# A change to a kernel

A Trainium2 kernel in raw Bass for eight cores. Each change is traced through the code before it is run; then its result is given, and at the end why.

## The inputs

From the reference program:

~~~python
kernel_name = 'mk_prb_d2_jaxref_r8_879a21'
~~~

The reference program's inputs, by name, type and shape, before any split over the cores:

~~~text
L0_attn_inputs: float32 [4, 512, 512]
L0_attn_conv_w: float32 [3, 512, 384]
L0_attn_conv_b: float32 [384]
L0_attn_wq: float32 [128, 16, 64]
L0_attn_bq: float32 [16, 64]
L0_attn_wk: float32 [128, 16, 64]
L0_attn_bk: float32 [16, 64]
L0_attn_wv: float32 [128, 16, 64]
L0_attn_bv: float32 [16, 64]
L0_attn_wo: float32 [16, 64, 128]
L0_attn_bo: float32 [128]
L0_attn_proj_w: float32 [128, 512]
L0_attn_proj_b: float32 [512]
L0_ffn_W_base: float32 [512, 512]
L0_ffn_b_base: float32 [512]
L0_ffn_W_router: float32 [8, 512]
L0_ffn_A_stack: float32 [8, 16, 512]
L0_ffn_B_stack: float32 [8, 512, 16]
L1_attn_wq: float32 [512, 512]
L1_attn_bq: float32 [512]
L1_attn_wk: float32 [512, 512]
L1_attn_bk: float32 [512]
L1_attn_wv: float32 [512, 512]
L1_attn_bv: float32 [512]
L1_attn_wl: float32 [512, 512]
L1_attn_bl: float32 [512]
L1_ffn_qweight_gu: uint32 [64, 2752]
L1_ffn_qzeros_gu: uint32 [4, 344]
L1_ffn_scales_gu: float32 [4, 2752]
L1_ffn_g_idx_gu: int32 [512]
L1_ffn_qweight_down: uint32 [172, 512]
L1_ffn_qzeros_down: uint32 [10, 64]
L1_ffn_scales_down: float32 [10, 512]
L1_ffn_g_idx_down: int32 [1376]
~~~

## The kernel

This version passes the check below. Parts that the changes do not touch are left out, as marked.

~~~python
import math
from contextlib import ExitStack
import concourse.bass as bass
from concourse import mybir
F32 = mybir.dt.float32
BF16 = mybir.dt.bfloat16
U32 = mybir.dt.uint32
U16 = mybir.dt.uint16
U8 = mybir.dt.uint8
I32 = mybir.dt.int32
ALU = mybir.AluOpType
ACT = mybir.ActivationFunctionType
AX_X = mybir.AxisListType.X
P = 128
CORES = 8
BATCH, SEQ, D = 4, 512, 512
L = BATCH * SEQ // CORES
HALVES = SEQ // L
NT = L // P
KD = D // P
EPS = 1e-5
TAPS = 3
# ... lines 23 to 26 left out
HG = 4
# ... lines 28 to 30 left out
ORDER = tuple((hg, b) for first in range(0, NHG - 2) for hg, b in ((first, 0), (first, 1))) + tuple((hg, b) for b in range(NBLK) for hg in range(NHG - 2, NHG))
# ... lines 32 to 50 left out
H1, DH1 = 32, 16
N_W1 = 3 * KD * D
STAGE = 92 * 1024
KEYS_AT = 32768 + 4096 + 4096 + 16384
QPARTS = (0, 0, 0, 1, 1, 2)
KPARTS = (0, 1, 2, 0, 1, 0)
KS = len(QPARTS) * DH1
HPT = P // DH1
NQ = D // P
NQK = 2 * NQ
TPG = 4
NG = P // TPG
NCH = NT
HB = NG // 2
OB = 4
OA = NG // OB
INTER = 1376
FT = -(-INTER // P)
NPACK = 8
G_GU, G_D = D // P, INTER // P
GU_COLS = 2 * FT * P
GU_ROW = GU_COLS + GU_COLS // NPACK
D_ROW = D + D // NPACK
N_INDEX = KD + FT
C_SHIFT, C_LOW, C_ONES, C_GROUP, C_WRAPPED, N_CONTROL = N_INDEX, N_INDEX + 1, N_INDEX + 2, N_INDEX + 3, N_INDEX + 4, N_INDEX + 5
B_CONV, B_Q, B_K, B_V, B_O, B_Q1, B_K1 = 0, 3, 11, 19, 27, 28, 32
N_BF = 36
def spread(ap, n):
    return ap.unsqueeze(2).broadcast_to([ap.shape[0], ap.shape[1], n])
def by_place(ap):
    return ap.rearrange("p (c q g) -> p c q g", q=TPG, g=NG)
def by_token(ap):
    return ap.rearrange("p (c g q) -> p c q g", q=TPG, g=NG)
def carrier_of(nc, ctx, name):
    s = ctx.enter_context(nc.semaphore(name))
    return lambda eng: eng.sem_inc(s, 1)
SIZE = {F32: 4, BF16: 2, U32: 4, I32: 4}
SBUF_FIRST = 16512
class Sbuf:
    def __init__(self, nc):
        self.nc, self.next = nc, SBUF_FIRST
    def __call__(self, name, shape, dt, offset):
        return self.nc.alloc_sbuf_tensor_at(name, shape, dt, offset=offset)
    def bytes_of(self, shape, dt):
        return -(-math.prod(shape[1:]) * SIZE[dt] // 32) * 32
    def small(self, name, shape, dt=F32):
        t = self(name, shape, dt, self.next)
        self.next += self.bytes_of(shape, dt)
        return t
    def room(self, size):
        first = self.next
        self.next += size
        return first
    def row(self, offset, shapes):
        made = []
        for name, shape, dt in shapes:
            made.append(self(name, shape, dt, offset))
            offset += self.bytes_of(shape, dt)
        return made
def layer0(nc, ctx, at, ps, x, w_conv_in, w_rest_in, bias_f, proj_b, base_b, ident, ident_bf, causal, iota8,
           w1_in, gu_packed_in, gu_table, gu_zeros, index_rows, d_packed_in, d_table, index_in, keep):
    x1, idf, w_conv, xin, w1, gu, idx, w1_loaded, w, dpk, sh, bf = (keep[n] for n in "x1 idf w_conv xin w1 gu idx w1_loaded w_rest dpk sh bf".split())
    def sem(name):
        return ctx.enter_context(nc.semaphore(name))
    sb = at.small
    pk, zt = at.row(at.stage + KEYS_AT, (("pk", [P, KD, GU_COLS // 4], U32), ("zt", [P, 2, GU_COLS // 4], U32)))
    xT, conv, kh, prob, probT, qh, vh, a, har, hT, brow = at.row(at.stage, (
        ("xT", [P, KD, LC], F32), ("conv", [P, 3, L], F32), ("kh", [P, NPAIR, 2, L], F32), ("prob", [P, 3, HG * P], F32),
        ("probT", [P, 2, HG * P], F32), ("qh", [P, NPAIR, L], F32), ("vh", [P, NBLK, H0 * DH0], F32), ("a", [P, L], F32),
        ("har", [P, NT, AR], F32), ("hT", [P, L], F32), ("brow", [P, D], F32)))
    o, brow2, neg = at.row(at.stage + KEYS_AT + 6 * GU_COLS, (("o", [P, NPAIR, L], F32), ("brow2", [P, D], F32), ("neg", [P, HG * P], BF16)))
    tab, = at.row(at.stage + 4 * (KD * LC + 3 * L + 2 * NPAIR * L), (("tab", [P, GU_COLS // 2], F32),))
    ir, near, same, chosen = at.row(at.stage + 4 * (KD * LC + 3 * L + 2 * NPAIR * L + 3 * HG * P + 2 * HG * P + NPAIR * L), (
        ("ir", [P, P], I32), ("near", [P, P], F32), ("same", [P, P], F32), ("chosen", [P, P], F32)))
    idb = sb("idb", [P, P], BF16)
    io8 = sb("io8", [P, NT * NE])
# ... lines 127 to 130 left out
    sums = sb("sums", [P, 3, HG])
# ... lines 132 to 137 left out
    rmx = sb("rmx", [P, NT])
    rp = sb("rp", [P, NT, NE])
    rs = sb("rs", [P, NT])
    top = sb("top", [P, NT, 8])
    topi = sb("topi", [P, NT, 8], U32)
    topf = sb("topf", [P, NT, 8])
    wsel = sb("wsel", [P, NT, 2])
    eq = sb("eq", [P, 2, NT, NE])
    comb = sb("comb", [P, NT, NE])
    MM, SC, PT, AV, BASE = 0, 2, 4, 5, 6
    CONV = (MM, MM + 1, BASE)
    XT = SC
# ... lines 150 to 177 left out
    SELECTED = 2
    GROUPS = ((0, 512), (512, 1024), (1024, GU_COLS // 2))
    CHOICE = ((XT, XT + 1, XT + 2, XT + 3), (MM, MM + 1, BASE, BASE + 1), (XT, XT + 1, XT + 2, XT + 3))
# ... lines 181 to 188 left out
    gi, shift_gu, low, ones = sh[:, 0:N_INDEX], *(sh[:, n:n + 1].bitcast(U32) for n in (C_SHIFT, C_LOW, C_ONES))
# ... lines 190 to 192 left out
    def gu_turned(dve, k):
        z = gu[:, k, GU_COLS:GU_ROW].bitcast(U32)
        dve.wait_ge(gu_in[k], 16)
        dve.tensor_scalar(z, z, ones, None, ALU.bitwise_xor).then_inc(gu_z_turned, 1)
    def gu_split(dve, k):
        zv = gu[:, k, GU_COLS:GU_ROW].bitcast(U32).rearrange("p (b n) -> p b n", b=2 * FT)
# ... lines 199 to 204 left out
    def gu_summed(dve, k):
# ... lines 206 to 208 left out
        dve.tensor_tensor(v, v, zt[:, k % 2, :].bitcast(U16), ALU.add).then_inc(gu_sum, 1)
    def gu_scaled(dve, k, half):
        c = slice(half * GU_COLS // 2, (half + 1) * GU_COLS // 2)
# ... lines 212 to 215 left out
        dve.scalar_tensor_tensor(v, pk[:, k, :].bitcast(U8)[:, c], 16.0, v, ALU.subtract, ALU.mult).then_inc(gu_made, 1)
    keep["gu_steps"] = (gu_nibbles, gu_turned, gu_split, gu_summed, gu_scaled)
    def mm_bank(use, hg=0):
        n = {"q": 3 * hg + (hg > 0), "k": 3 * hg + 1 + (hg > 0), "v": 3 * hg + 2 + (hg > 0), "ar": 3, "hT": 3 * NHG + 1, "wo": 3 * NHG + 2}[use]
        return MM + n % 2
    def tile_rows(t):
        return min(P, LC - t * P)
    def on_sync(sp):
# ... lines 224 to 229 left out
        sp.dma_start(idf[:], ident).then_inc(ident_in, 16)
        sp.dma_start(w_conv[:, 0:CONV_LOAD], w_conv_in[:, 0:CONV_LOAD]).then_inc(conv_in[0], 16)
        for n in range(1, N_CONV_LOADS):
            c = slice(n * CONV_LOAD, (n + 1) * CONV_LOAD)
            sp.dma_start(w_conv[:, c], w_conv_in[:, c]).then_inc(conv_in[n], 16)
            packed(n - 1)
        sp.dma_start(bf[:], bias_f).then_inc(const_in, 16)
# ... lines 237 to 239 left out
        def rest(n):
            c = slice(*REST_LOADS[n])
# ... lines 242 to 250 left out
        for n in range(3):
            c = slice(n * KD * D, (n + 1) * KD * D)
            sp.dma_start(w1[:, c], w1_in[:, c]).then_inc(w1_loaded[n], 16)
# ... lines 254 to 257 left out
    def on_pool(pool):
# ... lines 259 to 263 left out
        def gather(k):
            first, table = (GU_COLS, gu_zeros) if k < SELECTED else (0, gu_table)
            pool.indirect_dma_start(gu[:, k, first:GU_ROW], None, table, bass.IndirectOffsetOnAxis(idx[:, k:k + 1], 0)).then_inc(gu_in[k], 16)
# ... lines 267 to 272 left out
        for n, c in enumerate((slice(0, 1), slice(1, NTC))):
# ... lines 274 to 281 left out
        for s in range(STEPS):
            pool.wait_ge(rsum_ready, s + 1)
            pv = prob[:, s % 3, :].rearrange("p (h k) -> p h k", h=HG)
            pool.tensor_tensor(pv, pv, spread(rsum[:, s % 3, :], P), ALU.mult).then_inc(prob_ready, 1)
            if s == S_RESIDUAL:
                pool.wait_ge(brow_in, 32)
                pool.tensor_tensor(brow[:], brow[:], brow2[:], ALU.add).then_inc(brow_ready, 1)
                pool.wait_ge(brow_ready, 1)
                pool.wait_ge(res_in, 16)
            if S_RESIDUAL <= s < S_RESIDUAL + NT:
                t = s - S_RESIDUAL
                pool.tensor_tensor(x1[:, t, :], x1[:, t, :], brow[:], ALU.add).then_inc(res_ready, 1)
# ... lines 294 to 307 left out
    def on_act(act):
        def spread_out(n):
            first, end = GROUPS[n]
            for r in range(KD):
                c = r % 2 * GU_COLS // 2
                act.wait_ge(group_full, KD * n + r + 1)
                act.activation(gu[:, r // 2, c + first:c + end], ps[:, CHOICE[n][r], 0:end - first], ACT.Copy).then_inc(group_out, 1)
        def bias(col, r=slice(0, P)):
            return bf[r, col:col + 1]
        def queries(hg):
            act.wait_ge(q_full, hg + 1)
            for hp in range(2):
                act.activation(qh[:, 2 * hg + hp, :], ps[:, mm_bank("q", hg), hp * L:(hp + 1) * L], ACT.Identity,
                               bias=bias(B_Q + 2 * hg + hp)).then_inc(q_ready, 1)
        def even_keys(hg):
            act.wait_ge(k_full, hg + 1)
            r = slice(0, DH0)
            for hp in range(2):
                act.activation(kh[r, 2 * hg + hp, 0, :], ps[r, mm_bank("k", hg), hp * L:(hp + 1) * L], ACT.Identity,
                               bias=bias(B_K + 2 * hg + hp, r)).then_inc(k_even_ready, 1)
        def exps(s):
# ... lines 329 to 331 left out
            for h in range(HG):
                e = act.activation(prob[:, s % 3, h * P:(h + 1) * P], ps[:, SC + s % 2, h * P:(h + 1) * P], ACT.Exp,
                                   bias=nmx[:, s % 3, h:h + 1], scale=DH0 ** -0.5, accum_out=sums[:, s % 3, h:h + 1])
            e.then_inc(exp_done, 1)
        def outputs(s):
            hg, b = ORDER[s]
            act.wait_ge(av_done, s + 1)
            c = slice(0, L) if s < PAIRED else slice(b * P, (b + 1) * P)
            for hp in range(2):
                act.activation(o[:, 2 * hg + hp, c], ps[:, AV, hp * L + c.start:hp * L + c.stop], ACT.Identity,
                               bias=bias(B_V + 2 * hg + hp)).then_inc(o_ready, 1)
# ... lines 343 to 347 left out
        def projected(t):
            act.wait_ge(wo_done, t + 1)
            act.activation(a[:, t * P:(t + 1) * P], ps[:, mm_bank("wo"), t * P:(t + 1) * P], ACT.Identity, bias=bias(B_O)).then_inc(a_ready, 1)
        for k in range(0, KD, 2):
            act.wait_ge(xt_done, k + 1)
            act.activation(xT[:, k, :], ps[:, XT + k, 0:LC], ACT.Copy).then_inc(xT_act, 1)
        spread_out(2)
        act.wait_ge(const_in, 16 * N_CONST)
        for m in range(3):
            act.wait_ge(conv_full, m + 1)
            act.activation(conv[:, m, :], ps[:, CONV[m], 0:L], ACT.Identity, bias=bias(B_CONV + m)).then_inc(conv_ready, 1)
# ... lines 359 to 362 left out
        act.activation(har[:], ps[:, mm_bank("ar"), 0:NT * AR].rearrange("p (t n) -> p t n", t=NT), ACT.Copy).then_inc(har_ready, 1)
        queries(1)
        even_keys(1)
        for s in range(STEPS + 3):
# ... lines 367 to 374 left out
            if s == S_ADAPTERS:
                act.wait_ge(hT_full, 1)
                act.activation(hT[:], ps[:, mm_bank("hT"), 0:L], ACT.Copy).then_inc(hT_ready, 1)
# ... lines 378 to 384 left out
    def on_dve(dve):
        def norm():
# ... lines 387 to 393 left out
            def guarded(first, end, n):
                dve.wait_ge(mv_done, end)
                dve.tensor_scalar(veps[:, first:end], mv[:, first:end, 1], EPS, None, ALU.add).then_inc(ve_ready, 1)
# ... lines 397 to 405 left out
            for t in range(NTC):
                v = xin[0:tile_rows(t), t, :]
                dve.wait_ge(rstd_ready, min(t, 1) + 1)
                dve.tensor_scalar(v, v, mv[0:tile_rows(t), t, 0:1], rstd[0:tile_rows(t), t:t + 1], ALU.subtract, ALU.mult).then_inc(xn_ready, 1)
        def choose():
# ... lines 411 to 419 left out
            dve.scalar_tensor_tensor(chosen[:], near[:], wrapped, same[:], ALU.is_equal, ALU.add).then_inc(choice_chain, 1)
# ... lines 421 to 435 left out
        def odd_keys(hg):
            dve.wait_ge(k_full, hg + 1)
            r = slice(DH0, P)
            for hp in range(2):
                dve.tensor_scalar(kh[r, 2 * hg + hp, 1, :], ps[r, mm_bank("k", hg), hp * L:(hp + 1) * L],
                                  bf[r, B_K + 2 * hg + hp:B_K + 2 * hg + hp + 1], None, ALU.add).then_inc(k_odd_ready, 1)
# ... lines 442 to 471 left out
        def router_combine():
# ... lines 473 to 476 left out
            for j in range(2):
                e = dve.tensor_tensor(eq[:, j, :, :], eq[:, j, :, :], spread(wsel[:, :, j], NE), ALU.mult)
            chain(12, e)
            chain(R_STEPS, dve.tensor_tensor(comb[:], eq[:, 0, :, :], eq[:, 1, :, :], ALU.add))
        def router_weigh():
            for t in range(NT):
                hv = har[:, t, 0:ER].rearrange("p (e r) -> p e r", e=NE)
                dve.scalar_tensor_tensor(hv, hv, LORA_SCALE, spread(comb[:, t, :], RANK), ALU.mult, ALU.mult).then_inc(comb_ready, 1)
        ROUTER = (router_shift, router_probs, router_top, router_share, router_combine, router_weigh)
        def maxes(s):
            dve.wait_ge(sc_full, s + 1)
            dve.tensor_reduce(mx[:, s % 3, :], ps[:, SC + s % 2, :].rearrange("p (h k) -> p h k", h=HG), AX_X, ALU.max).then_inc(mx_ready, 1)
# ... lines 489 to 491 left out
            dve.tensor_scalar(nmx[:, s % 3, :], mx[:, s % 3, :], -DH0 ** -0.5, None, ALU.mult).then_inc(nmx_ready, 1)
        def recips(s):
# ... lines 494 to 496 left out
            dve.reciprocal(rsum[:, s % 3, :], sums[:, s % 3, :]).then_inc(rsum_ready, 1)
# ... lines 498 to 502 left out
        def tile_sum(t):
            dve.wait_ge(base_full, t + 1)
            dve.wait_ge(res_ready, NT)
            dve.tensor_tensor(x1[:, t, :], ps[:, BASE + t, :], x1[:, t, :], ALU.add).then_inc(x1_ready, 1)
            dve.wait_ge(x1_ready, t + 1)
            dve.bn_stats(keep["stats1"][:, t, :], x1[:, t, :]).then_inc(st1_done, 1)
        def tile_moments(t):
# ... lines 510 to 513 left out
            dve.tensor_scalar(keep["veps1"][:, t:t + 1], keep["mv1"][:, t, 1:2], EPS, None, ALU.add).then_inc(keep["ve1_ready"], 1)
# ... lines 515 to 518 left out
        for k in range(1, KD, 2):
            dve.wait_ge(xt_done, k + 1)
            dve.tensor_copy(xT[:, k, :], ps[:, XT + k, 0:LC]).then_inc(xT_dve, 1)
# ... lines 522 to 538 left out
        for s in range(STEPS + 3):
# ... lines 540 to 553 left out
            if s in S_ROUTER:
                ROUTER[S_ROUTER.index(s)]()
    def on_pe(pe):
        def transposes_in():
            for t in range(NTC):
                pe.wait_ge(xn_ready, t + 1)
                for k in range(KD):
                    r = tile_rows(t)
                    last = pe.transpose(ps[:, XT + k, t * P:t * P + r], xin[0:r, t, k * P:(k + 1) * P], idf[0:r, 0:r])
                    if t == NTC - 1:
                        last.then_inc(xt_done, 1)
        def scales_chosen(n):
            first, end = GROUPS[n]
            for r in range(KD):
                own = slice(P // KD * r, P // KD * r + G_GU)
                pe.matmul(ps[:, CHOICE[n][r], 0:end - first], chosen[own, :], tab[own, first:end], start=True, stop=True).then_inc(group_full, 1)
        def convolution():
            for j in range(TAPS):
                for k in range(KD):
# ... lines 573 to 580 left out
                    first, end = j + k == 0, j == TAPS - 1 and k == KD - 1
                    for m in range(3):
                        last = pe.matmul(ps[:, CONV[m], 0:L], w_conv[:, c + m * W:c + (m + 1) * W], xT[:, k, j:j + L], start=first, stop=end)
# ... lines 584 to 624 left out
        def tokens(t):
            return slice(1 + t * P, 1 + (t + 1) * P)
        def project_ar():
# ... lines 628 to 630 left out
            for t in range(NT):
                for k in range(KD):
                    last = pe.matmul(ps[:, mm_bank("ar"), t * AR:(t + 1) * AR], xT[:, k, tokens(t)], w[:, R_AR + k * AR:R_AR + (k + 1) * AR],
                                     start=(k == 0), stop=(k == KD - 1))
            last.then_inc(ar_full, 1)
        def base(t):
            pe.wait_ge(rest_in[4], 16)
            for k in range(KD):
                last = pe.matmul(ps[:, BASE + t, :], xT[:, k, tokens(t)], w[:, R_BASE + k * D:R_BASE + (k + 1) * D], start=(k == 0), stop=False, skip_group_check=True)
            if t == NT - 1:
                last.then_inc(base_read, 1)
        def scores(s):
# ... lines 643 to 649 left out
            bank = ps[:, SC + s % 2, :]
            pe.matmul(bank, idb[:], neg[:], start=True, stop=False, skip_group_check=True)
            for hp in range(2):
                last = pe.matmul(bank[:, hp * 2 * P:(hp + 1) * 2 * P], qh[:, 2 * hg + hp, b * P:(b + 1) * P],
                                 kh[:, 2 * hg + hp, :, b * P:(b + 1) * P], start=False, stop=(hp == 1), skip_group_check=True)
            last.then_inc(sc_full, 1)
        def transposes(s):
# ... lines 657 to 659 left out
            for h in range(HG):
                last = pe.transpose(ps[:, PT, h * P:(h + 1) * P], prob[:, s % 3, h * P:(h + 1) * P], idf[:])
            last.then_inc(tr_full, 1)
        def weighted(s):
# ... lines 664 to 671 left out
            for h in range(HG):
                r, c = DH0 * (h % 2), h // 2 * L + b * P
                last = pe.matmul(ps[r:r + DH0, AV, c:c + P], vh[:, b, (hg * HG + h) * DH0:(hg * HG + h + 1) * DH0],
                                 probT[:, s % 2, h * P:(h + 1) * P], start=True, stop=True, skip_group_check=True)
            last.then_inc(av_done, 1)
        def out_proj(hg, c, evacuated):
# ... lines 678 to 681 left out
            for hp in range(2):
                n = 2 * hg + hp
                last = pe.matmul(ps[:, mm_bank("wo"), c], w[:, R_WO + n * W:R_WO + (n + 1) * W], o[:, n, c], start=(n == 0), stop=(n == NPAIR - 1), skip_group_check=True)
            if hg == NHG - 1:
                last.then_inc(wo_done, 1)
        def added(t):
            pe.wait_ge(a_ready, t + 1)
            pe.matmul(ps[:, BASE + t, :], a[:, t * P:(t + 1) * P], w[:, R_PROJ:R_PROJ + D], start=False, stop=True, skip_group_check=True).then_inc(base_full, 1)
        def adapters(t):
            pe.wait_ge(hT_ready, 1)
            pe.wait_ge(rest_in[6], 16)
            pe.matmul(ps[:, BASE + t, :], hT[:, t * P:(t + 1) * P], w[:, R_B:R_B + D], start=False, stop=False, skip_group_check=True)
        def adapters_turned():
            pe.wait_ge(comb_ready, NT)
            pe.wait_ge(k_even_ready, 2 * NHG)
            pe.wait_ge(k_odd_ready, 2 * NHG)
            for t in range(NT):
                last = pe.transpose(ps[:, mm_bank("hT"), t * P:(t + 1) * P], har[:, t, 0:ER], idf[:])
# ... lines 700 to 716 left out
        for s in range(STEPS + 3):
# ... lines 718 to 724 left out
            if s in S_BASE:
                base(S_BASE.index(s))
            if s == S_ADAPTERS:
                adapters_turned()
                out_proj(0, slice(0, L), NBLK)
            if s == STEPS:
                out_proj(1, slice(0, L), PAIRED)
            if s == STEPS + 1:
                for t in range(NT):
                    adapters(t)
                out_proj(NHG - 2, slice(0, P), PAIRED + 2)
                out_proj(NHG - 1, slice(0, P), PAIRED + 4)
# ... lines 737 to 739 left out
            if s == STEPS + 2:
                out_proj(NHG - 2, slice(P, L), PAIRED + 6)
            if 3 <= s:
                weighted(s - 3)
        out_proj(NHG - 1, slice(P, L), PAIRED + 8)
        added(1)
    return on_sync, on_pool, on_act, on_dve, on_pe
def layer1(nc, ctx, at, ps, bias_f, bv1, d_table, qk_dram, out, keep):
    x1, idf, w1, gu, d, idx, mv, w1_loaded, dpk, sh, bf = (keep[n] for n in "x1 idf w1 gu d idx mv1 w1_loaded dpk sh bf".split())
    def sem(name):
        return ctx.enter_context(nc.semaphore(name))
    sb = at.small
    NH = 4
    third = 4 * KD * D
# ... lines 754 to 765 stand in the diff
    mx, sm, rs = at.row(at.stage + 32768 + 4096, (("mx1", [P, NCH, NG], F32), ("sm1", [P, NCH, NG], F32), ("rs1", [P, NCH, NG], F32)))
# ... lines 767 to 791 stand in the diff
    def placed(c, k):
        return xT[:, k:k + 2, c * P:(c + 1) * P].rearrange("p k (q g) -> p k q g", q=TPG)
    def turned_in(c, k):
        return ps[:, XT[c][k // 2], 0:2 * P].rearrange("p (k g q) -> p k q g", k=2, g=NG)
    def on_sync(sp):
        sp.dma_start(bvb[:], bass.AP(bv1.tensor, 0, [[0, P], [1, D]])).then_inc(const_in, 16)
        for u in range(NQK):
            sp.wait_ge(s_["lo_ready"], u + 1)
            sp.dma_start(qk_dram[u // NQ, u % NQ].rearrange("w p t -> p w t"), qk3[:, u, :, :]).then_inc(qk_out[u // NQ], 16)
            if u % NQ == NQ - 1:
                n, dst, parts = ((0, qb, QPARTS), (1, kb, KPARTS))[u // NQ]
                sp.wait_ge(qk_out[n], 16 * NQ)
                for place, part in enumerate(parts):
                    src = bass.AP(qk_dram.tensor, (n * NQ * 3 + part) * P * L, [[HPT * L, DH1], [3 * P * L, NQ], [1, HPT * L]])
                    own = dst[place:KS:len(parts), :, :].rearrange("p (u h) t -> p u (h t)", h=HPT)
                    sp.dma_start(own, src).then_inc(qk_in, 16)
        for t in range(NT):
            sp.wait_ge(s_["y_done"], t + 1)
            sp.dma_start(out[t * P:(t + 1) * P, :], x1[:, t, :]).then_inc(out_out, 16)
        sp.wait_ge(out_out, 16 * NT)
    def on_pool(pool):
        def gather(n):
            pool.indirect_dma_start(d[:, n, :], None, d_table, bass.IndirectOffsetOnAxis(idx[:, KD + n:KD + n + 1], 0)).then_inc(d_in, 16)
# ... lines 815 to 908 stand in the diff
            dve.wait_ge(keep["rstd_ready1"], t + 1)
            dve.tensor_scalar(xn[:, t, :].rearrange("p (b r) -> p b r", b=NPACK), x1[:, t, :].rearrange("p (r b) -> p b r", b=NPACK),
                              mv[:, t, 0:1], rstd[:, t:t + 1], ALU.subtract, ALU.mult).then_inc(s_["xn_ready1"], 1)
        def rest(u):
            dve.wait_ge(s_["hi_ready"], u + 1)
            if u >= 2:
                dve.wait_ge(s_["lo_ready"], u - 1)
            dve.scalar_tensor_tensor(rf[:, u % 2, :], ps[:, QK[u // 2], u % 2 * L:(u % 2 + 1) * L], bf[:, B_Q1 + u:B_Q1 + u + 1], qk3[:, u, 0, :], ALU.add, ALU.subtract).then_inc(s_["r_ready"], 1)
        def value_rows(c):
            dve.wait_ge(const_in, 16)
            dve.wait_ge(s_["v_full1"], c + 1)
            dve.wait_ge(s_["qk_full"], NQ // 2)
# ... lines 921 to 933 stand in the diff
                g = slice(hf * HB, (hf + 1) * HB)
                v = ps[:, SC + hf, :].rearrange("p (g t) -> p g t", t=H1)
                dve.tensor_reduce(mx[:, c, g], v, AX_X, ALU.max).then_inc(s_["mx_ready1"], 1)
            for hf in range(2):
                g = slice(hf * HB, (hf + 1) * HB)
                v = ps[:, SC + hf, :].rearrange("p (g t) -> p g t", t=H1)
                dve.wait_ge(s_["mx_ready1"], 2 * c + 2)
                dve.tensor_tensor(S[:, c, g, :], v, spread(mx[:, c, g], H1), ALU.subtract).then_inc(s_["sub_ready"], 1)
        def sums(c):
            dve.wait_ge(s_["exp_ready"], c + 1)
            dve.tensor_reduce(sm[:, c, :], S[:, c, :, :], AX_X, ALU.add).then_inc(s_["sum_ready"], 1)
            dve.wait_ge(s_["sum_ready"], c + 1)
            dve.reciprocal(rs[:, c, :], sm[:, c, :]).then_inc(s_["rs_ready"], 1)
# ... lines 947 to 966 stand in the diff
            dve.tensor_scalar(v, v, shift, low, ALU.logical_shift_right, ALU.bitwise_and).then_inc(s_["d_nib"], 1)
        def d_prepared():
            dve.wait_ge(d_in, 16 * FT)
            z, half = d[:, :, D:D_ROW].bitcast(U32), D // NPACK
            dve.tensor_scalar(z, z, ones, None, ALU.bitwise_xor).then_inc(s_["d_z_turned"], 1)
            dve.wait_ge(s_["d_z_turned"], 1)
            dve.wait_ge(s_["lo_ready"], NQK)
            dve.tensor_scalar(dzt[:, :, 0:half], z, low, None, ALU.bitwise_and).then_inc(s_["d_z_split"], 1)
        def d_summed():
            z, half = d[:, :, D:D_ROW].bitcast(U32), D // NPACK
# ... lines 977 to 979 left out
            v = dpk[:].rearrange("p n c -> p (n c)").bitcast(U16)
            dve.tensor_tensor(v, v, dzt[:].rearrange("p n c -> p (n c)").bitcast(U16), ALU.add).then_inc(s_["d_sum"], 1)
        def d_scaled(n):
            dve.wait_ge(s_["d_sum"], 1)
            v = d[:, n, 0:D]
            dve.scalar_tensor_tensor(v, dpk[:, n, :].bitcast(U8), 16.0, v, ALU.subtract, ALU.mult).then_inc(s_["d_made"], 1)
        def gated(m):
            b = m % 2
            dve.wait_ge(s_["th_done"], m + 1)
            dve.scalar_tensor_tensor(gs[:, b, :], th[:, b, :], 1.0, ps[:, MM + b, 0:L], ALU.add, ALU.mult).then_inc(s_["gs_done"], 1)
            dve.wait_ge(s_["gs_done"], m + 1)
            if m >= NH:
                dve.wait_ge(s_["down_done"], m - NH + 1)
            dve.tensor_tensor(by_token(h[:, m % NH, :]), by_place(gs[:, b, :]), by_place(ps[:, MM + b, L:2 * L]), ALU.mult).then_inc(s_["h_ready"], 1)
        tile_sum, tile_moments = keep["tile_steps"]
        norm(0)
        tile_sum(1)
        tile_moments(1)
        norm(1)
        nibbles, turned, split, summed, scaled = keep["gu_steps"]
        for k in LATE:
            nibbles(dve, k)
            turned(dve, k)
            split(dve, k)
            summed(dve, k)
# ... lines 1005 to 1012 stand in the diff
                value_rows(0)
        value_rows(1)
        gated(0)
# ... lines 1016 to 1023 stand in the diff
                gated(m)
            for f, c in before.get(m, ()):
                f(c)
            if 2 < m + 1 < FT:
                d_scaled(m + 1)
            for f, c in after.get(m, ()):
                f(c)
        for t in range(NT):
            dve.wait_ge(s_["down_done"], FT + t)
            dve.wait_ge(s_["x1c_ready"], NCH)
            v = x1[:, t, :].rearrange("p (i b) -> p b i", b=2)
            dve.scalar_tensor_tensor(v, ps[:, ACC + t, :].rearrange("p (b i) -> p b i", b=2), 0.5, v, ALU.mult, ALU.add).then_inc(s_["y_done"], 1)
    def on_pe(pe):
        def transposes_in(c):
            pe.wait_ge(s_["xn_ready1"], c + 1)
            for k in range(KD):
                last = pe.transpose(ps[:, XT[c][k // 2], k % 2 * P:(k % 2 + 1) * P], xn[:, c, k * P:(k + 1) * P], idf[:])
# ... lines 1041 to 1049 stand in the diff
            for k in range(KD):
                if u == 0:
                    input_ready(t, k)
                c = (u // NQ * KD + k) * D + u % NQ * P
                first = u % 2 * L + t * P
                last = pe.matmul(ps[:, QK[u // 2], first:first + P], w1[:, c:c + P], xT[:, k, t * P:(t + 1) * P], start=(k == 0), stop=(k == KD - 1), skip_group_check=True)
            if t == NCH - 1 and u % 2:
                last.then_inc(s_["qk_full"], 1)
        def project_v(c):
            pe.wait_ge(w1_loaded[2], 16)
            for k in range(KD):
                n = (2 * KD + k) * D
                last = pe.matmul(ps[:, V[c], :], xT[:, k, c * P:(c + 1) * P], w1[:, n:n + D], start=(k == 0), stop=(k == KD - 1))
            last.then_inc(s_["v_full1"], 1)
        def scores(c):
            pe.wait_ge(qk_in, 16 * (len(QPARTS) + len(KPARTS)))
            if c > 0:
                pe.wait_ge(s_["sub_ready"], 2 * c)
            for g in range(NG):
                for q in range(TPG):
                    t = c * P + NG * q + g
                    col = (g % HB) * H1
                    last = pe.matmul(ps[32 * q:32 * q + 32, SC + g // HB, col:col + H1], qb[:, :, t], kb[:, :, t],
# ... lines 1073 to 1102 stand in the diff
            if m < 2:
                pe.wait_ge(s_["y_ready"], 1)
                if m == 1:
                    pe.wait_ge(s_["r_ready"], 2)
            else:
                pe.wait_ge(s_["h_ready"], m - 1)
            for up in range(2):
                for k in range(KD):
                    last = pe.matmul(ps[:, MM + m % 2, up * L:(up + 1) * L], gu_tile(m, k, up), xT[:, k, :], start=(k == 0), stop=(k == KD - 1))
            last.then_inc(s_["gu_full"], 1)
        def down(n):
            if n == 0:
                pe.wait_ge(s_["r_ready"], NQK)
            pe.wait_ge(s_["h_ready"], n + 1)
            pe.wait_ge(s_["d_made"], n + 1)
            for t in range(NT):
                last = pe.matmul(ps[:, ACC + t, :], h[:, n % NH, t * P:(t + 1) * P], d[:, n, 0:D], start=(n == 0), stop=(n == FT - 1), skip_group_check=True)
                if t == NT - 1 or n == FT - 1:
                    last.then_inc(s_["down_done"], 1)
        for c in range(NCH):
            transposes_in(c)
            for u in range(NQK):
                project_qk(u, c)
# ... lines 1126 to 1133 stand in the diff
                weighted(M_WEIGHTED.index(m))
            if m >= LAG:
                down(m - LAG)
        for n in range(FT - LAG, FT):
            down(n)
    return on_sync, on_pool, on_act, on_dve, on_pe
def block_kernel(nc, x, w_conv_in, w_rest_in, bias_f, proj_b, base_b, w1_in, bv1, gu_packed_in, gu_table, gu_zeros, index_rows, d_packed_in, d_table, index_in,
                 ident, ident_bf, causal, iota8, out):
    qk_dram = nc.dram_tensor("qk_dram", [2, NQ, 3, P, L], BF16, kind="Internal").ap()
    with ExitStack() as ctx:
        at = Sbuf(nc)
        keep = {"x1": at.small("x1", [P, NT, D]), "idf": at.small("idf", [P, P]), "gu": at.small("gu", [P, KD, GU_ROW]),
                "idx": at.small("idx", [P, N_INDEX], U32), "sh": at.small("sh", [P, N_CONTROL], I32),
                "stats1": at.small("stats1", [P, NT, 6]), "mv1": at.small("mv1", [P, NT, 2]), "veps1": at.small("veps1", [P, NT]), "rstd1": at.small("rstd1", [P, NT]), "dpk": at.small("dpk", [P, FT, D // 4], U32), "bf": at.small("bf", [P, N_BF])}
        at.w1 = at.room(4 * N_W1)
        keep["w_conv"], keep["xin"] = at.row(at.w1, (("w_conv", [P, N_CONV], F32), ("xin", [P, NTC, D], F32)))
        keep["w1"] = at("w1", [P, N_W1], F32, at.w1)
        at.rest = at.room(max(4 * N_REST, 4 * FT * (D_ROW + D // 4)))
        keep["w_rest"], keep["d"] = at("w_rest", [P, N_REST], F32, at.rest), at("d", [P, FT, D_ROW], F32, at.rest)
        at.stage = at.room(STAGE)
        keep["d_in"] = ctx.enter_context(nc.semaphore("d_in"))
        keep["w1_loaded"] = [ctx.enter_context(nc.semaphore(f"w1_loaded{n}")) for n in range(3)]
        for n in ("gu_made", "dpk_in", "base_full", "st1_done", "ve1_ready", "rstd_ready1"):
            keep[n] = ctx.enter_context(nc.semaphore(n))
        ps = ctx.enter_context(nc.psum_tensor("ps", [P, 8, 512], F32))
        first_layer = layer0(nc, ctx, at, ps, x, w_conv_in, w_rest_in, bias_f, proj_b, base_b, ident, ident_bf, causal, iota8,
                             w1_in, gu_packed_in, gu_table, gu_zeros, index_rows, d_packed_in, d_table, index_in, keep)
        second_layer = layer1(nc, ctx, at, ps, bias_f, bv1, d_table, qk_dram, out, keep)
# ... lines 1162 to 1198 left out
def kernel(**inputs):
# ... lines 1200 to 1204 left out
    w_rest = np.concatenate([
        a["L0_attn_wq"].reshape(W, H0 * DH0), a["L0_attn_wk"].reshape(W, H0 * DH0), a["L0_attn_wv"].reshape(W, H0 * DH0),
        tiles(np.concatenate([a["L0_ffn_A_stack"].reshape(ER, D).T, a["L0_ffn_W_router"].T], 1)), tiles(a["L0_ffn_W_base"].T),
        tiles(a["L0_attn_wo"].reshape(H0 * DH0, W)), a["L0_attn_proj_w"],
        a["L0_ffn_B_stack"].transpose(0, 2, 1).reshape(ER, D)], 1)
    by_d = lambda w: np.ascontiguousarray(w.reshape(-1, HPT, DH1, *w.shape[1:]).swapaxes(1, 2)).reshape(w.shape)
    bias_f = np.concatenate([a[n].reshape(-1, P).T for n in (
        "L0_attn_conv_b", "L0_attn_bq", "L0_attn_bk", "L0_attn_bv", "L0_attn_bo")]
        + [by_d(a[n]).reshape(-1, P).T for n in ("L1_attn_bq", "L1_attn_bk")], 1)
    by_nibble = np.arange(D).reshape(D // NPACK, NPACK).T.reshape(-1)
    wv1 = a["L1_attn_wv"].reshape(H1, DH1, D).transpose(1, 0, 2).reshape(D, D)
    bv1 = a["L1_attn_bv"].reshape(H1, DH1).T.reshape(D)
    w1 = np.concatenate([tiles(w.T[by_nibble]) for w in (by_d(a["L1_attn_wq"]), by_d(a["L1_attn_wk"]), wv1)], 1)
# ... lines 1218 to 1221 left out
    index = np.concatenate([a["L1_ffn_g_idx_gu"][by_nibble], padded(a["L1_ffn_g_idx_down"], 0)[rows]]).reshape(-1, P).T
    index = np.concatenate([index, control], 1).astype(np.int32)
# ... lines 1224 to 1233 left out
    shared = {
        "w_conv_in": tiles(a["L0_attn_conv_w"].reshape(TAPS * D, 3 * W)), "w_rest_in": w_rest, "bias_f": bias_f,
        "proj_b": a["L0_attn_proj_b"], "base_b": a["L0_ffn_b_base"], "w1_in": w1, "bv1": bv1,
        "gu_packed_in": words(np.concatenate([gu_bytes, gu_bytes], 0).reshape(P, -1)), "gu_table": gu_table, "gu_zeros": gu_zeros, "index_rows": index_rows,
        "d_packed_in": words(d_bytes.reshape(P, -1)), "d_table": d_table, "index_in": index,
        "ident": np.eye(P, dtype=np.float32), "ident_bf": np.eye(P).astype(ml_dtypes.bfloat16),
        "causal": np.tile(above, (1, HG)), "iota8": np.tile(np.arange(NE, dtype=np.float32), (P, NT)),
# ... lines 1241 to 1250 left out
~~~

## The check

Each version is built for the chip and then run in the instruction-level simulator with its race detector on. The run must end, and the outputs must be finite and agree with the reference within bounds. A version can fail by a data race, a semaphore race, a deadlock, NaN or inf, wrong values, a read of memory that it has not written, or a refusal by the build. The simulator fills memory that was never written with NaN and refuses most reads of bytes that still belong to an earlier tile. The race detector takes semaphore waits and drains, with what follows from them, as order. Queue order serves between TensorE's matmuls and transposes, except in the row-tile case below; on another engine it does not order a compute instruction's write after an earlier compute instruction's read, whatever the distance. It also counts as data races, when nothing orders them, two engines on one PSUM bank and 32-partition quadrant, reads included; two matmuls from different row tiles of one tiling mode into one bank and quadrant; and two Pool instructions in which different Q7 cores both read or both write the same 16 partitions, the cores being counted from each operand's start partition. A wait on an engine's compute instruction covers its earlier compute instructions. Most reads of SBUF or PSUM bytes last written under another tensor's name are refused, padding included.

## Change 1, to the kernel above

~~~diff
--- before.py
+++ after.py
@@ -754,12 +754,8 @@
     yf, vT = at.row(at.w1, (("yf", [P, NCH, D], F32), ("vT", [P, NCH, D], F32)))
     S, = at.row(at.w1 + third, (("S", [P, NCH, NG, H1], F32),))
     th, gs, h = at.row(at.w1 + 2 * third, (("th", [P, 2, L], F32), ("gs", [P, 2, L], F32), ("h", [P, NH, L], F32)))
-    vb, xT, xn, qb, kb, vp3, qk3 = at.row(at.stage, (
-        ("vb", [P, NCH, NG, 2, TPG, 2, DH1], BF16), ("xT1", [P, KD, L], F32), ("xn1", [P, NT, D], F32),
-        ("qb", [KS, H1, L], BF16), ("kb", [KS, H1, L], BF16), ("vp3", [P, NCH, NG, 3, DH1], BF16), ("qk3", [P, NQK, 3, L], BF16)))
-    pp, osb = at.row(at.stage + KEYS_AT - 16384, (("pp", [P, NCH, 3, NG * H1], BF16), ("osb", [P, OA, OB, H1], F32)))
-    T, cx, ct = at.row(at.stage + KEYS_AT + 16384 + 6144, (
-        ("T", [P, NCH, NG * H1], F32), ("cx", [P, OA * TPG, DH1], F32), ("ct", [P, NCH // 2, DH1, H1], F32)))
+    T, ct, qk3 = at.row(at.stage, (("T", [P, NCH, NG * H1], F32), ("ct", [P, NCH, DH1, H1], F32), ("qk3", [P, NQK, 3, L], BF16)))
+    xT, xn, qb, kb = at.row(at.stage + 32768, (("xT1", [P, KD, L], F32), ("xn1", [P, NT, D], F32), ("qb", [KS, H1, L], BF16), ("kb", [KS, H1, L], BF16)))
     dzt = at("dzt", [P, FT, D // 4], U32, at.rest + 4 * FT * D_ROW)
     rf = at("rf", [P, 2, L], F32, at.rest + 4 * FT * D_ROW)
     bvb = at("bvb", [P, D], F32, at.stage + STAGE - 4 * D)
@@ -767,25 +763,22 @@
     veps = keep["veps1"]
     rstd = keep["rstd1"]
     MM, ACC, SC, OUT = 0, 2, 4, 6
-    TR = SC
     XT, QK, V = ((OUT, SC), (SC + 1, OUT)), (MM + 1, ACC, ACC + 1, SC), (MM, OUT + 1)
     carry = carrier_of(nc, ctx, "carrier1")
     const_in, qk_in, out_out = sem("const1_in"), sem("qk_in"), sem("out_out")
     qk_out = [sem("q_out"), sem("k_out")]
     d_in = keep["d_in"]
-    names = ("zeroed1 xn_ready1 xt_done1 xT_act1 xT_dve1 "
+    names = ("xn_ready1 xt_done1 xT_act1 "
              "qk_full v_full1 hi_ready r_ready mid_ready lo_ready y_ready sc_full1 mx_ready1 sub_ready exp_ready "
-             "vT_ready vh_ready vr_ready vm_ready vl_ready v_hm_placed v_l_placed sum_ready rs_ready p_ready T_ready ph_ready T_rest pm_ready pl_ready "
-             "av_done1 o_ready1 otr_full cx_ready ct_ready x1c_ready gu_full th_done gs_done h_ready down_done y_done "
+             "vT_ready sum_ready rs_ready p_ready T_ready "
+             "av_done1 ct_ready x1c_ready gu_full th_done gs_done h_ready down_done y_done "
              "d_nib d_z_turned d_z_split d_sum d_made")
     s_ = {n: sem(n) for n in names.split()}
-    def v_view(c):
-        return vT[:, c, :].rearrange("p (d g) -> p g d", g=NG)
     def gu_tile(m, k, up):
         c = (2 * m + up) * P
         return gu[:, k, c:c + P]
     shift, low, ones = (sh[:, n:n + 1].bitcast(U32) for n in (C_SHIFT, C_LOW, C_ONES))
-    M_SCORES, M_WEIGHTED, M_TURNED = (3, 4), (7, 8), (8, 9)
+    M_SCORES, M_WEIGHTED = (4, 5), (7, 8)
     LATE = (KD - 1,)
     LAG = 3
     D_SECOND = 4 * R_WO // (4 * D_ROW)
@@ -815,94 +808,49 @@
         def last_qk(u):
             pool.wait_ge(s_["mid_ready"], u + 1)
             pool.tensor_tensor(qk3[:, u, 2, :], rf[:, u % 2, :], qk3[:, u, 1, :], ALU.subtract).then_inc(s_["lo_ready"], 1)
-        def v_rest(c):
-            pool.wait_ge(s_["vh_ready"], c + 1)
-            pool.tensor_tensor(v_view(c), v_view(c), vp3[:, c, :, 0, :], ALU.subtract).then_inc(s_["vr_ready"], 1)
-        def v_last(c):
-            pool.wait_ge(s_["vm_ready"], c + 1)
-            pool.tensor_tensor(vp3[:, c, :, 2, :], v_view(c), vp3[:, c, :, 1, :], ALU.subtract).then_inc(s_["vl_ready"], 1)
         def normalise(c):
             pool.wait_ge(s_["rs_ready"], c + 1)
             pool.tensor_tensor(S[:, c, :, :], S[:, c, :, :], spread(rs[:, c, :], H1), ALU.mult).then_inc(s_["p_ready"], 1)
-        def last_part(c):
-            pool.wait_ge(s_["pm_ready"], c + 1)
-            pool.tensor_tensor(pp[:, c, 2, :], T[:, c, :], pp[:, c, 1, :], ALU.subtract).then_inc(s_["pl_ready"], 1)
         def context(c):
             pool.wait_ge(s_["ct_ready"], c + 1)
             v = x1[:, c, :].rearrange("p (h d) -> p h d", d=DH1)
-            pool.tensor_tensor(v, v, ct[:, 0, :, :].rearrange("p d h -> p h d"), ALU.add).then_inc(s_["x1c_ready"], 1)
+            pool.tensor_tensor(v, v, ct[:, c, :, :].rearrange("p d h -> p h d"), ALU.add).then_inc(s_["x1c_ready"], 1)
         pool.wait_ge(keep["base_full"], NT)
         for n in range(D_SECOND, FT):
             gather(n)
         for u in range(NQK):
-            g = slice(u % NQ * (NG // NQ), (u % NQ + 1) * (NG // NQ))
-            pool.memset(vb[:, u // NQ, g].rearrange("p g n q w d -> p (g n q w d)").bitcast(U32), 0).then_inc(s_["zeroed1"], 1)
-        for u in range(NQK):
             last_qk(u)
-        for c in range(NCH):
-            v_rest(c)
-        for c in range(NCH):
-            v_last(c)
-        for f, c in ((normalise, 0), (normalise, 1), (last_part, 0), (last_part, 1), (context, 0), (context, 1)):
+        for f, c in ((normalise, 0), (normalise, 1), (context, 0), (context, 1)):
             f(c)
     def on_act(act):
-        def qk_parts(u):
+        def qk_high(u):
             act.wait_ge(s_["qk_full"], u // 2 + 1)
             act.activation(qk3[:, u, 0, :], ps[:, QK[u // 2], u % 2 * L:(u % 2 + 1) * L], ACT.Identity, bias=bf[:, B_Q1 + u:B_Q1 + u + 1]).then_inc(s_["hi_ready"], 1)
+        def qk_mid(u):
             act.wait_ge(s_["r_ready"], u + 1)
             act.activation(qk3[:, u, 1, :], rf[:, u % 2, :], ACT.Copy).then_inc(s_["mid_ready"], 1)
-        def v_first(c):
-            act.wait_ge(s_["vT_ready"], c + 1)
-            act.activation(vp3[:, c, :, 0, :], v_view(c), ACT.Copy).then_inc(s_["vh_ready"], 1)
-        def v_mid(c):
-            act.wait_ge(s_["vr_ready"], c + 1)
-            act.activation(vp3[:, c, :, 1, :], v_view(c), ACT.Copy).then_inc(s_["vm_ready"], 1)
-        def place_l(c):
-            act.wait_ge(s_["vl_ready"], c + 1)
-            act.wait_ge(s_["zeroed1"], NQK)
-            for q in range(TPG):
-                r = slice(32 * q, 32 * q + 32)
-                last = act.activation(vb[r, c, :, 1, q, 0, :], vp3[r, c, :, 2, :], ACT.Copy)
-            last.then_inc(s_["v_l_placed"], 1)
         def exps(c):
             act.wait_ge(s_["sub_ready"], 2 * c + 2)
             v = S[:, c, :, :].rearrange("p g t -> p (g t)")
             act.activation(v, v, ACT.Exp, scale=DH1 ** -0.5).then_inc(s_["exp_ready"], 1)
-        def prob_hi(c):
-            act.wait_ge(s_["T_ready"], c + 1)
-            act.wait_ge(s_["sc_full1"], NCH)
-            act.activation(pp[:, c, 0, :], T[:, c, :], ACT.Copy).then_inc(s_["ph_ready"], 1)
-        def prob_mid(c):
-            act.wait_ge(s_["T_rest"], c + 1)
-            act.activation(pp[:, c, 1, :], T[:, c, :], ACT.Copy).then_inc(s_["pm_ready"], 1)
-        def o_copy(c):
-            act.wait_ge(s_["av_done1"], c + 1)
-            if c > 0:
-                act.wait_ge(s_["otr_full"], c)
-            for hf in range(2):
-                act.activation(osb[:, :, 2 * hf:2 * hf + 2, :].rearrange("p a b h -> p b a h"),
-                               ps[:, OUT + hf, :].rearrange("p (b a h) -> p b a h", b=2, h=H1), ACT.Copy).then_inc(s_["o_ready1"], 1)
         def gate_tanh(m):
             act.wait_ge(s_["gu_full"], m + 1)
             if m >= 2:
                 act.wait_ge(s_["gs_done"], m - 1)
             act.activation(th[:, m % 2, :], ps[:, MM + m % 2, 0:L], ACT.Tanh, scale=0.5).then_inc(s_["th_done"], 1)
-        for c, k in ((0, 0), (0, 2), (1, 0)):
+        for c, k in ((0, 0), (0, 2), (1, 0), (1, 2)):
             act.wait_ge(s_["xt_done1"], 2 * c + k // 2 + 1)
             act.activation(placed(c, k), turned_in(c, k), ACT.Copy).then_inc(s_["xT_act1"], 1)
+        qk_high(0)
         for u in range(NQK):
-            qk_parts(u)
-        v_first(0)
-        gate_tanh(0)
-        v_first(1)
-        v_mid(0)
-        gate_tanh(1)
-        v_mid(1)
-        at = {2: ((place_l, 0),), 3: ((place_l, 1), (exps, 0)), 4: ((exps, 1),), 5: ((prob_hi, 0), (prob_mid, 0)), 6: ((prob_hi, 1), (prob_mid, 1)), 7: ((o_copy, 0),), 8: ((o_copy, 1),)}
+            if u + 1 < NQK:
+                qk_high(u + 1)
+            qk_mid(u)
+        at = {M_SCORES[0]: (exps, 0), M_SCORES[1]: (exps, 1)}
         for m in range(FT):
-            if m > 1:
-                gate_tanh(m)
-            for f, c in at.get(m, ()):
+            gate_tanh(m)
+            if m in at:
+                f, c = at[m]
                 f(c)
     def on_dve(dve):
         def norm(t):
@@ -921,13 +869,6 @@
             dve.tensor_tensor(yf[:, c, :], ps[:, V[c], :], bvb[:], ALU.add).then_inc(s_["y_ready"], 1)
             dve.wait_ge(s_["y_ready"], c + 1)
             dve.transpose(vT[:, c, :], yf[:, c, :]).then_inc(s_["vT_ready"], 1)
-        def place_hm(c):
-            dve.wait_ge(s_["vm_ready"], c + 1)
-            dve.wait_ge(s_["zeroed1"], NQK)
-            for q in range(TPG):
-                r = slice(32 * q, 32 * q + 32)
-                last = dve.tensor_copy(vb[r, c, :, 0, q, :, :], vp3[r, c, :, 0:2, :])
-            last.then_inc(s_["v_hm_placed"], 1)
         def max_sub(c):
             dve.wait_ge(s_["sc_full1"], c + 1)
             for hf in range(2):
@@ -947,20 +888,9 @@
         def turn(c):
             dve.wait_ge(s_["p_ready"], c + 1)
             dve.transpose(T[:, c, :], S[:, c, :, :].rearrange("p g t -> p (g t)")).then_inc(s_["T_ready"], 1)
-        def prob_rest(c):
-            dve.wait_ge(s_["ph_ready"], c + 1)
-            dve.tensor_tensor(T[:, c, :], T[:, c, :], pp[:, c, 0, :], ALU.subtract).then_inc(s_["T_rest"], 1)
         def fold(c):
-            dve.wait_ge(s_["otr_full"], c + 1)
-            if c > 0:
-                dve.wait_ge(s_["ct_ready"], c)
-            for hf in range(2):
-                v = ps[:, TR + hf, :].rearrange("p (n w d) -> p n d w", w=2, d=DH1)
-                dve.tensor_reduce(cx[:, hf * HB:(hf + 1) * HB, :], v, AX_X, ALU.add).then_inc(s_["cx_ready"], 1)
-            dve.wait_ge(s_["cx_ready"], 2 * c + 2)
-            if c > 0:
-                dve.wait_ge(s_["x1c_ready"], c)
-            dve.transpose(ct[:, 0, :, :].rearrange("p d h -> p (d h)"), cx[:].rearrange("p n d -> p d n")).then_inc(s_["ct_ready"], 1)
+            dve.wait_ge(s_["av_done1"], c + 1)
+            dve.transpose(ct[:, c, :, :].rearrange("p d h -> p (d h)"), ps[:, OUT + c, :]).then_inc(s_["ct_ready"], 1)
         def d_nibbles():
             dve.wait_ge(keep["dpk_in"], 16)
             v = dpk[:].rearrange("p n c -> p (n c)")
@@ -1005,8 +935,6 @@
             for half in range(2):
                 scaled(dve, k, half)
         d_nibbles()
-        dve.wait_ge(s_["xt_done1"], 2 * NCH)
-        dve.tensor_copy(placed(1, 2), turned_in(1, 2)).then_inc(s_["xT_dve1"], 1)
         for u in range(NQK):
             rest(u)
             if u == 1:
@@ -1016,8 +944,9 @@
         d_prepared()
         gated(1)
         d_summed()
-        d_scaled(0)
-        before = {2: ((place_hm, 0), (d_scaled, 1), (d_scaled, 2)), 3: ((max_sub, 0),), 4: ((sums, 0), (max_sub, 1), (place_hm, 1)), 5: ((turn, 0), (sums, 1), (prob_rest, 0)), 6: ((turn, 1), (prob_rest, 1))}
+        for n in range(3):
+            d_scaled(n)
+        before = {4: ((max_sub, 0),), 5: ((sums, 0), (max_sub, 1)), 6: ((turn, 0), (sums, 1)), 7: ((turn, 1),)}
         after = {8: ((fold, 0),), 9: ((fold, 1),)}
         for m in range(FT):
             if m > 1:
@@ -1041,9 +970,7 @@
                 if k % 2:
                     last.then_inc(s_["xt_done1"], 1)
         def input_ready(c, k):
-            pe.wait_ge(s_["xT_act1"], (k // 2 + 1, KD // 2 + 1)[c])
-            if c == 1 and k >= 2:
-                pe.wait_ge(s_["xT_dve1"], 1)
+            pe.wait_ge(s_["xT_act1"], c * (KD // 2) + k // 2 + 1)
         def project_qk(u, t):
             if t == 0 and u % NQ == 0:
                 pe.wait_ge(w1_loaded[u // NQ], 16)
@@ -1073,30 +1000,14 @@
                                      start=True, stop=True, skip_group_check=True)
             last.then_inc(s_["sc_full1"], 1)
         def weighted(c):
-            pe.wait_ge(s_["pl_ready"], c + 1)
-            pe.wait_ge(s_["v_hm_placed"], c + 1)
-            pe.wait_ge(s_["v_l_placed"], c + 1)
-            if c > 0:
-                pe.wait_ge(s_["o_ready1"], 2 * c)
-            if c == 0:
-                pe.wait_ge(s_["y_ready"], NCH)
+            pe.wait_ge(s_["T_ready"], c + 1)
+            pe.wait_ge(s_["vT_ready"], NCH)
             for g in range(NG):
-                out_g = ps[:, OUT + g // HB, (g % HB) * H1:(g % HB + 1) * H1]
-                p3 = [pp[:, c, n, g * H1:(g + 1) * H1] for n in range(3)]
-                v_hm, v_l0 = (vb[:, c, g, n, :, :, :].rearrange("p q w d -> p (q w d)") for n in range(2))
-                for n in range(3):
-                    pe.matmul(out_g, v_hm, p3[n], start=(n == 0), stop=False, skip_group_check=True)
-                last = pe.matmul(out_g, v_l0, p3[0], start=False, stop=True, skip_group_check=True)
+                for q in range(TPG):
+                    own = slice(32 * q, 32 * q + 32)
+                    last = pe.matmul(ps[own, OUT + c, :].rearrange("p (d g) -> p g d", g=NG)[:, g, :], T[own, c, g * H1:(g + 1) * H1],
+                                     vT[own, c, :].rearrange("p (d g) -> p g d", g=NG)[:, g, :], start=True, stop=True, skip_group_check=True)
             last.then_inc(s_["av_done1"], 1)
-        def transposes_out(c):
-            pe.wait_ge(s_["o_ready1"], 2 * c + 2)
-            if c == 0:
-                pe.wait_ge(s_["sub_ready"], 2 * NCH)
-            else:
-                pe.wait_ge(s_["cx_ready"], 2 * c)
-            for n in range(OA):
-                last = pe.transpose(ps[:, TR + n // 4, (n % 4) * P:(n % 4 + 1) * P], osb[:, n, :, :].rearrange("p b h -> p (b h)"), idf[:])
-            last.then_inc(s_["otr_full"], 1)
         def gate_up(m):
             if m == 0:
                 pe.wait_ge(keep["gu_made"], 2 * KD)
@@ -1126,8 +1037,6 @@
             project_v(c)
         for m in range(FT):
             gate_up(m)
-            if m in M_TURNED:
-                transposes_out(M_TURNED.index(m))
             if m in M_SCORES:
                 scores(M_SCORES.index(m))
             if m in M_WEIGHTED:
~~~

### Trace

1. The diff in order.
- Layout: vb, vp3, pp, osb and cx go; T, ct and qk3 move to the start of the stage; xT, xn, qb and kb sit at stage+32768.
- Names: semaphores of the bf16 split go; M_SCORES becomes (4, 5); TR and M_TURNED go.
- Pool: memsets, v_rest, v_last and last_part go; context reads `ct[:, c]`.
- ACT: qk_parts splits into qk_high and qk_mid with a new order; it now also takes placed(1, 2).
- DVE: place_hm and prob_rest go; fold transposes straight from bank OUT+c; `before` is rescheduled.
- PE: input_ready counts only xT_act1; weighted becomes 32-row fp32 matmuls; transposes_out goes.

2. Layout. T is 2·1024·4 = 8192 B, ct 2·16·32·4 = 4096 B, qk3 8·3·256·2 = 12288 B, so the row ends at stage+24576, below 32768. xT starts at 32768, xn at 36864, qb at 40960 and kb at 57344, ending at 73728. The old row began with vb of 2·32·2·4·2·16·2 = 32768 B, so these four keep their offsets. bvb at 94208−2048 = 92160 is clear. Each of T, ct and qk3 is written under its own name before its first read: T by turn, ct by fold, qk3 by ACT and Pool.

3. Does qk3 at stage+12288 overwrite layer-0 data still in use? It lies over kh and prob. Its first writer, qk_high(0), waits on qk_full, whose PE queue follows layer 0's scores, transposes and the normalised x1. That closes the overlap.

4. The input copies. ACT goes through (0,0), (0,2), (1,0), (1,2), raising xT_act1 to 1, 2, 3, 4. `pe.wait_ge(s_["xT_act1"], c * (KD // 2) + k // 2 + 1)` asks 1, 1, 2, 2 for c=0 and 3, 3, 4, 4 for c=1, which matches. transposes_in(1) writes bank 6 again for k=2, after project_qk(0, 0) has waited for 2, so the bank-6 read of (0,0) is over.

5. Weighted. For q, operands lie on partitions 32q to 32q+31, and the output on the same partitions of bank 6+c. Could different row tiles meet in one bank and quadrant? Row tile q writes only quadrant q, so they do not. `start=True` clears bits, not data, as the Trainium skill's PSUM page says, and each group is one matmul onto its own 16 strided columns, so earlier columns stay.

6. Waits around weighted. weighted(0) needs T_ready ≥ 1 and vT_ready ≥ 2. The latter covers DVE's read of bank 7 as V[1]. Bank 6 was last read by ACT for (1,2), which PE passed with xT_act1 ≥ 4. fold(c) waits av_done1 ≥ c+1 and reads bank 6+c, while weighted(1) writes bank 7 during fold(0). No clash. The context chain through ct_ready and x1c_ready stays, and ct now has one slot per c, so the removed slot waits are not needed.

7. The qk split. The old qk_parts(u) read PSUM for high(u), then waited `r_ready >= u + 1` before mid(u), so high(u+1) came after DVE's rest(u) had finished. The new order is high(0), high(1), mid(0), high(2), mid(1), …, high(7), mid(6), mid(7). Does a bank get two readers?

8. u=0 by hand. QK = (1, 2, 3, 4). `act.wait_ge(s_["qk_full"], u // 2 + 1)` asks 1 for both u=0 and u=1. high(0) reads bank 1 columns 0 to 255, and hi_ready becomes 1. high(1) follows with the wait already met and reads bank 1 columns 256 to 511, on all 128 partitions. DVE's rest(0) has `dve.wait_ge(s_["hi_ready"], u + 1)`, which is 1, met by high(0) alone, and reads `ps[:, QK[u // 2], ...]`, also bank 1 on 128 partitions. The two reads touch different columns of the same bank in all four quadrants.

9. Does anything order high(1) and rest(0)? ACT's only wait before high(1) is qk_full ≥ 1. The r_ready wait stands in qk_mid(0), after high(1). On the DVE side the hi_ready wait is for 1, not 2, and rest(0) has no lo_ready wait as u < 2. What DVE does before rest(0), the LATE steps and d_nibbles, waits on nothing that high(1) raises. So neither precedes the other. The Trainium skill's PSUM page says that ScalarE and VectorE reads of one bank and quadrant collide, disjoint columns included, and the check counts them as a data race.

10. Middle and last pairs. high(3) comes after mid(0) and before mid(1). rest(2) waits hi_ready ≥ 3 and lo_ready ≥ 1. high(3) follows mid(1), which needs r_ready ≥ 2, but nothing there waits for rest(2), so bank 2 has the same pair. For u=6, high(7) and rest(6) meet on bank 4. For odd u, high(u+1) is in the next bank, so those pairs are clean.

11. Deadlock? rest(2) needs lo_ready ≥ 1, which comes from mid(0), which needs rest(0). high(2) needs only qk_full ≥ 2 from PE. The chain advances for all u. In the rescheduled part, max_sub(0) at DVE m=4 needs scores(0), issued after gate_up(4), and gate_up(7) needs h_ready ≥ 6, which gated(5) gives. turn(1) before DVE m=8 feeds weighted(1) at PE m=8. No cycle appears.

12. Weighing. Layout, xT copies, weighted and fold all close. What remains is ACT's early high(u+1) against DVE's rest(u) for even u on banks 1, 2, 3 and 4, with no semaphore between them in the printed lines. It is met in the opening part of layer 1, before the outputs could be compared. The forecast is that the race detector refuses it as a PSUM bank conflict.

Verdict before the run: it fails with a data race (chance of passing: 5 in 100).

### Result

The version failed with a data race.

~~~text
PsumBankConflict: PSUM bank conflict (core 0): DVE READ(ps) and the earlier Activation READ(ps) both use PSUM bank 1, partitions 0-31, and nothing orders them: the earlier instruction is Activation instruction #91 and engine DVE is only synchronized with Activation instructions through #90.
Prior Instruction I-463 : ACT Activation wait:S[qk_full]>=1 out=[dt.bfloat16@qk3_116_set+768:[[6144, 128], [1, 256]]] in=[dt.float32@ps_set+768:[[4096, 128], [1, 256]], dt.float32@bf_59_set+29:[[36, 128], [1, 1]], 1, 0] func=ActivationFunctionType.Identity  update:S[hi_ready]++1
Current Instruction I-808 : DVE TensorScalarPtr wait:S[hi_ready]>=1 out=[dt.float32@rf_122_set:[[512, 128], [1, 256]]] in=[dt.float32@ps_set+512:[[4096, 128], [1, 256]], dt.float32@bf_59_set+28:[[36, 128], [1, 1]], dt.bfloat16@qk3_116_set:[[6144, 128], [1, 256]]] op0=AluOpType.add reverse0=False op1=AluOpType.subtract reverse1=False apply_transpose=False is_tensor_scalar_addr=False is_scalar_tensor_tensor=True is_tensor_tensor_scan=False negate_second_output=False  update:S[r_ready]++1
~~~

## Trying a fix

Steps 8 to 10 found it: high(1) is the prior I-463 (qk_full>=1, ps+768), rest(0) the current I-808 (hi_ready>=1, ps+512), both on bank 1. The repair makes each rest wait for both highs of its bank. A second slip needs mending: fold leaves the result at partition 32q+g, but turned_in put token 4g+q there.

~~~diff
--- before.py
+++ after.py
@@ -786,5 +786,5 @@
         return xT[:, k:k + 2, c * P:(c + 1) * P].rearrange("p k (q g) -> p k q g", q=TPG)
     def turned_in(c, k):
-        return ps[:, XT[c][k // 2], 0:2 * P].rearrange("p (k g q) -> p k q g", k=2, g=NG)
+        return ps[:, XT[c][k // 2], 0:2 * P].rearrange("p (k q g) -> p k q g", k=2, g=NG)
     def on_sync(sp):
         sp.dma_start(bvb[:], bass.AP(bv1.tensor, 0, [[0, P], [1, D]])).then_inc(const_in, 16)
@@ -859,5 +859,5 @@
                               mv[:, t, 0:1], rstd[:, t:t + 1], ALU.subtract, ALU.mult).then_inc(s_["xn_ready1"], 1)
         def rest(u):
-            dve.wait_ge(s_["hi_ready"], u + 1)
+            dve.wait_ge(s_["hi_ready"], u // 2 * 2 + 2)
             if u >= 2:
                 dve.wait_ge(s_["lo_ready"], u - 1)
@@ -921,5 +921,5 @@
             if m >= NH:
                 dve.wait_ge(s_["down_done"], m - NH + 1)
-            dve.tensor_tensor(by_token(h[:, m % NH, :]), by_place(gs[:, b, :]), by_place(ps[:, MM + b, L:2 * L]), ALU.mult).then_inc(s_["h_ready"], 1)
+            dve.tensor_tensor(by_place(h[:, m % NH, :]), by_place(gs[:, b, :]), by_place(ps[:, MM + b, L:2 * L]), ALU.mult).then_inc(s_["h_ready"], 1)
         tile_sum, tile_moments = keep["tile_steps"]
         norm(0)
~~~

rest(0) and rest(1) wait for 2, then 4, 6 and 8. high(u+1) stands before mid(u) for even u, so no wait closes a cycle. With turned_in and h in natural order, position 32q+g is token 32q+g in the scores, values, ct, x1 and the feed-forward part alike, so the outputs should agree. The risk is an ordering fault in left-out lines, or another that the first report hid. Chance of passing: 86 in 100.

The patched version passed the check.

The run confirms that the patched order passes the check; it was not run on a chip. The new wait cures the collision. An even `rest(u)` gives up its overlap with `qk_high(u + 1)`, while the early highs stay. The edits to `turned_in` and `h` were never run apart, so the pass does not show that each is needed; for token order that rests on the printed index arithmetic alone.

## Why change 1 failed

The rule is in the check and on the Trainium skill's PSUM page: two engines on one bank and quadrant at the same time collide, reads included, and the check reports the pair where nothing orders it. That page measured wrong data and status 1004, so on a chip reads that overlap in time can return wrong data.

In the passing kernel `qk_parts(u)` waited for `r_ready` u+1 before the next high, so `rest(u)` had finished.

The second point is read from the code; no run showed it alone. Values that are added must stand for the same token. `x1` is stored in natural rows, and the old path through `osb` and `cx` brought the context back to row 4g+q. The direct transpose in `fold` has no such step, so unless another step restores the order, the copy into `xT` has to keep natural order, and `h` must then not be reordered by `by_token`.

The trace in hindsight. The forecast was right. Steps 8 and 9 decided it. Step 9's "ACT's only wait before high(1) is qk_full ≥ 1" is too wide: the copies into `xT` wait for `xt_done1` earlier in ACT's queue. No `rest` raises that semaphore, so the finding stands.

Step 10, "high(3) comes after mid(0) and before mid(1)", is false: the order is high(2), mid(1), high(3), mid(2), as the same step's later words "high(3) follows mid(1)" have it. Its finding on bank 2 stands.

Step 11, "high(2) needs only qk_full ≥ 2 from PE", is false: on ACT it also stands behind mid(0), which waits for `r_ready` 1. No cycle follows.

Step 12 says that "weighted and fold all close". By the printed index arithmetic they do not: the trace never followed the token order from `turned_in` to `context`. The failing run stopped before any output was compared.

Step 3's placing of kh and prob rests on `LC` and `NPAIR`, whose definitions are left out. The patched version keeps the change's layout, `weighted` and `fold`, and its pass bears out steps 2, 5 and 6 as far as the check reaches.

To carry over. When a change lets one engine run an iteration ahead of the semaphore that used to hold it, work out which PSUM bank the earlier-issued instruction now shares with the other engine's current one, even if both only read and the columns are disjoint; accesses that share a bank and quadrant need an order between them. When it removes a copy or transpose, follow the token order through to the addition as well.
